# A change to a kernel

A Trainium2 kernel in raw Bass. Each change is traced through the code before it is run; then its result is given, and at the end why.

## The inputs

From the reference program:

~~~python
kernel_name = 'mk_hybrid_d1_jaxref_r8_6378d1'
~~~

The reference program's inputs, by name, type and shape:

~~~text
L0_attn_a_x: float32 [2, 1024, 512]
L0_attn_a_bv_q: float32 [4, 128]
L0_attn_a_bv_k: float32 [4, 128]
L0_attn_a_bv_v: float32 [4, 128]
L0_attn_b_Wqkv: float32 [512, 544]
L0_attn_b_Wo: float32 [512, 512]
L0_ffn_weight: float32 [512, 512]
L0_ffn_bias: float32 [512]
L0_ffn_gate_w: float32 [8, 512]
L0_ffn_in_channel_scale: float32 [8, 512]
L0_ffn_out_channel_scale: float32 [8, 512]
~~~

## The kernel

This version passes the check below. Parts that the changes do not touch are left out, as marked.

~~~python
from contextlib import ExitStack
import numpy as np
import concourse.bass as bass
import concourse.mybir as mybir
F32 = mybir.dt.float32
F32R = mybir.dt.float32r
BF16 = mybir.dt.bfloat16
ALU = mybir.AluOpType
ACT = mybir.ActivationFunctionType
AX = mybir.AxisListType
B, T, D = 2, 1024, 512
P = 128
NT = T // P
KT = D // P
CH = 512
NC = T // CH
TPC = CH // P
HA = 4
HB, DH = 32, 16
HP = P // 2
G = HB // 2
GQ = 4
QR = 32
E = 8
EPS = 1e-5
NEG = -1e30
R_SLOPE, R_OFF, R_MAX = 3 * DH, 3 * DH + 2, 3 * DH + 4
NFIX = HP - R_SLOPE
NQS = 3
RS = 64
NPAIR = 3
NPB = 6
WORK = 2 * HA * T + 4 * TPC * CH + KT * CH
NKST = sum(2 * P * (a + 1) for a in range(NT // 2))
# ... lines 35 to 41 stand in the diff
    units, events, count = [], [], {"act": 0, "dve": 0}
    def unit(who, kind, *args):
        count[who] += 1
        units.append(dict(kind=kind, args=args, who=who, order=count[who], k=len(units), slot=len(units) % NPAIR))
        events.append(("unit", units[-1]))
    def step(kind, *args):
        events.append((kind,) + args)
    def norm(b, l, c, stats=TPC):
        for t in range(TPC * (c + 1) - stats, TPC * (c + 1)):
            step("stats", b, l, t)
        step("norm", b, l, c)
    def turn(b, l, c):
        for t in range(TPC * c, TPC * (c + 1), 2):
            unit("act", "turn", b, l, t)
    def outs(b, f, *tiles):
        for t in tiles:
            unit("dve", "out", b, f, t)
            if f == 1 and t % 2 == 1:
                step("store", b, t - 1)
    def head(b):
# ... lines 62 to 128 stand in the diff
                    step("stack", b, 2)
                if e[1] == "mt" and e[2] == MOVE_BEHIND:
# ... lines 131 to 148 stand in the diff
        outs(b, 1, *range(TPC, NT))
    return units, events
def softmax_events():
    groups = [(qt, half, kt) for qt in range(NT) for half in range(2) for kt in range(qt + 1)]
    extra = [[] for _ in groups]
    at, room_left = len(groups), 0
    first = []
    for qt in reversed(range(NT)):
        start = qt * (qt + 1) - LEAD
        if at > start:
            at, room_left = start, MAX_RATE
        us = [("mt", qt)] + [("max", qt, c, g) for c in reversed(range(qt // TPC + 1)) for g in reversed(range(G))]
        for u in us:
            if room_left == 0:
                at, room_left = at - 1, MAX_RATE
# ... lines 164 to 170 stand in the diff
        ev.append(("unit", "exp", qt, half, kt, 0))
        ev += ahead[:1]
        ev.append(("unit", "exp", qt, half, kt, 1))
        ev += ahead[1:2]
        waiting.append((qt, half, kt))
        if len(waiting) > LAG:
            q2, h2, k2 = waiting.pop(0)
            ev.append(("pv", q2, h2, k2))
            ev += after(q2, h2, k2)
        ev += ahead[2:]
# ... lines 181 to 187 stand in the diff
    return [("late", 1, ("unit", "ot", qt, half))] + ([("late", 2, ("unit", "tt", qt)), ("late", 3, ("unit", "wo", qt))] if half == 1 else [])
def put_off(ev):
    out, late = [], []
    for e in ev:
        if e[0] == "late":
            late.append([e[1], e[2]])
            continue
        out.append(e)
        if e[0] == "pv":
            for x in late:
                x[0] -= 1
            out += [x[1] for x in late if x[0] <= 0]
            late = [x for x in late if x[0] > 0]
    return out + [x[1] for x in late]
def build(nc, x_in, bv_q, bv_k, bv_v, wqkv_in, wo_in, w_in, bias_in, gate_in, ics_in, ocs_in, cq_in, ramp_in, out):
    units, events = plan()
    with ExitStack() as ctx:
# ... lines 205 to 208 left out
        def sem(name):
            return ctx.enter_context(nc.semaphore(name))
        x = sb("x", [P, NT, D])
        xnT = sb("xnT", [P, KT, T])
        h_split = sb("h_split", [P, 2, KT, CH], F32R)
        h_hi, h_lo = h_split[:, 0, :, :], h_split[:, 1, :, :]
        with nc.sbuf_tensor("xn", [P, NT, D], F32) as xn:
            pass
        qT_hi = sb("qT_hi", [P, NC, KT, CH], F32R)
        with nc.sbuf_tensor("work", [P, WORK], F32) as work:
            pass
        with nc.sbuf_tensor("before_early", [P, WORK - KT * CH], F32):
            with nc.sbuf_tensor("q_early", [P, KT, CH], F32R) as q_early:
                pass
# ... lines 223 to 228 stand in the diff
        wk = sb("wk", [P, KT, 2, HP])
        wo = sb("wo", [P, KT, D])
        wT = sb("wT", [P, KT, D], F32R)
        narrow = sb("narrow", [P, T + 2 * D], F32R)
        rT = narrow[0:RS, 0:T]
        scales = narrow[0:RS, T:T + 2 * D].rearrange("r (a n) -> r a n", a=2)
        gateT = sb("gateT", [P, KT, E])
        bias_bc = sb("bias_bc", [P, D])
        vbc = sb("vbc", [P, D])
        wqk = sb("wqk", [P, HA])
        cq = narrow[P - 4 * NFIX:P, :].rearrange("r (g q) -> r g q", q=P)
# ... lines 240 to 242 left out
        ones1 = sb("ones1", [1, P])
        ident = sb("ident", [P, P])
# ... lines 245 to 258 left out
        rt_hi = sb("rt_hi", [P, NT, E], F32R)
        rstk = sb("rstk", [P, NT, RS])
        vb = sb("vb", [P, NT, QR])
        mx = sb("mx", [P, 2, 2, HB])
        nmx = sb("nmx", [P, 2, HB])
# ... lines 264 to 269 stand in the diff
            v = work[:, at:at + n]
# ... lines 271 to 297 stand in the diff
        attT = xnT[:, 2, CH:T]
        att = xnT[:, 3, CH:T]
        pair = [psum(f"pair{i}", [P, 2, CH]) for i in range(NPAIR)]
        aux = [psum(f"aux{i}", [P, CH]) for i in range(2)]
        w_in_sem = sem("w_in_sem")
        x_loaded = [sem(f"x_loaded{i}") for i in range(NT // 2)]
        bind_loaded = sem("bind_loaded")
        small_loaded = sem("small_loaded")
        big_loaded = sem("big_loaded")
        scales_loaded = sem("scales_loaded")
        cq_loaded = sem("cq_loaded")
        cq_ready = sem("cq_ready")
        scales_step = sem("scales_step")
        stored = [sem(f"stored{i}") for i in range(NT // 2)]
        const_ready = sem("const_ready")
# ... lines 313 to 318 stand in the diff
        act_took = sem("act_took")
        dve_took = sem("dve_took")
        took = {"act": act_took, "dve": dve_took}
        ln_stats = sem("ln_stats")
# ... lines 323 to 325 left out
        xn_ready = sem("xn_ready")
        va_ready = sem("va_ready")
        qT_ready = sem("qT_ready")
        aw_masked = sem("aw_masked")
        av_done = sem("av_done")
        xa_added = sem("xa_added")
        biased = sem("biased")
# ... lines 333 to 337 left out
        os_ready = sem("os_ready")
        xf_added = sem("xf_added")
        keys_step = sem("keys_step")
        qT_split = sem("qT_split")
        kst_ready = sem("kst_ready")
        halves_zeroed = sem("halves_zeroed")
        stack_moved = [sem(f"stack_moved{i}") for i in range(NT // 2)]
        max_split = sem("max_split")
        max_ready = sem("max_ready")
        max_moved = [sem(f"max_moved{i}") for i in range(2)]
        pv_done = sem("pv_done")
        ot_ready = sem("ot_ready")
        rec_ready = sem("rec_ready")
        block = ctx.enter_context(nc.Block())
        LN = 4
        def took_at(u):
            return took[u["who"]], u["order"]
        unit_of = {(u["kind"],) + u["args"]: u for u in units}
        def turned(b, l, t):
            return took_at(unit_of["turn", b, l, t - t % 2])
        def norm_T(l, c):
            return xnT_early if (l, c) == (1, 0) else xnT[:, :, c * CH:(c + 1) * CH]
        def norm_index(b, l, c):
            return (LN * b + l) * NC + c
        def ffn_index(b, f, c):
            return (2 * b + f) * NC + c
        def tile_index(b, f, t):
            return (2 * b + f) * NT + t
        def last_max(b, qt):
            return unit_of["max", b, qt, qt // TPC, G - 1]
        def last_exp(b, qt):
            return unit_of["exp", b, qt, 1, qt, 1]
        exp_list = {b: [u for u in units if u["kind"] == "exp" and u["args"][0] == b] for b in range(B)}
        exp_index = {u["k"]: n for b in range(B) for n, u in enumerate(exp_list[b])}
        PV_PER = sum(2 * (q + 1) for q in range(NT))
        MASKS = TPC
        def pv_index(b, qt, half, kt):
            return b * PV_PER + qt * (qt + 1) + half * (qt + 1) + kt
        def diag_widths(c, i):
            return max(i * P - c * CH, 0)
        @block.sync
        def _(eng):
            xv = x_in.rearrange("b (t p) d -> b p t d", p=P)
            ov = out.rearrange("b (t p) d -> b p t d", p=P)
# ... lines 382 to 388 stand in the diff
                    r = j * HP + R_SLOPE
                    for i in range(2):
                        at = (2 * i + j) * NFIX
                        eng.dma_start(qs_words[r:r + NFIX, a % NQS, :, i * P:(i + 1) * P],
                                      cq[at:at + NFIX, :, :].bitcast(F32)).then_inc(stack_moved[a], 16)
                lo = a % 2 * 2 * P
# ... lines 395 to 424 left out
        def _(eng):
# ... lines 426 to 447 left out
            eng.memset(scale_raw, 0.0).then_inc(pads_ready, 1)
            def pad_weights():
                eng.wait_ge(big_loaded, 16 * 11)
                for j in range(2):
                    for part in range(3):
                        eng.tensor_copy(wk[:, :, j, part * DH:(part + 1) * DH], wqkv[:, :, HB * DH:HB * DH + DH]
                                        ).then_inc(pads_ready, 1)
            def after_norm(b, l, c):
                n = norm_index(b, l, c)
                mine = slice(TPC * c, TPC * (c + 1))
                eng.wait_ge(ln_var, n + 1)
# ... lines 459 to 479 stand in the diff
            def stack_keys(b, c):
                eng.wait_ge(keys_step, 4 * (b * NC + c + 1))
                for a in (2 * c, 2 * c + 1):
                    n_k = 2 * P * (a + 1)
                    for j in range(2):
                        r = j * HP
                        eng.tensor_tensor(kst[a][r:r + HP, j, :], keys[r:r + HP, 0:n_k], ramp[r:r + HP, T - n_k:T],
                                          ALU.add).then_inc(kst_ready, 1)
# ... lines 488 to 495 stand in the diff
                    stack_keys(*e[1]["args"])
        @block.scalar
        def _(eng):
# ... lines 499 to 501 left out
            eng.dma_start(gate[:, :], gate_in).then_inc(small_loaded, 16)
            eng.dma_start(bias1[:, :], bias_in.rearrange("(a n) -> a n", a=1)).then_inc(small_loaded, 16)
# ... lines 504 to 509 left out
            for kt in range(KT):
                for half in range(2):
                    w = wqkv[:, kt, 0:HB * DH].rearrange("p (m h n) -> p m h n", m=KT, h=2)
                    eng.dma_start(w[:, :, half, :],
                                  wqkv_in[kt * P:(kt + 1) * P, half * D // 2:(half + 1) * D // 2]
                                  .rearrange("p (m n) -> p m n", m=KT)).then_inc(big_loaded, 16)
            eng.dma_start(wqkv[:, :, HB * DH:], wqkv_in.rearrange("(k p) n -> p k n", p=P)[:, :, HB * DH:]
# ... lines 517 to 525 stand in the diff
                    eng.wait_ge(*took_at(unit_of["logits", b, f, c]))
                    eng.activation(lexp[:, mine, :], lsub[:, mine, :], ACT.Exp).then_inc(exp_ready, 1)
                if e[0] != "unit":
# ... lines 529 to 533 left out
                if kind == "turn":
                    _, l, t = args
                    at = t % TPC * P
                    eng.activation(norm_T(l, t // TPC)[:, :, at:at + 2 * P], bank[:, :, :].rearrange("p a (b q) -> p (a b) q", b=2),
                                   ACT.Copy).then_inc(act_took, 1)
                elif kind == "sig":
                    b, m, i = args
                    c = m // HA
# ... lines 542 to 552 stand in the diff
                elif kind == "ins":
                    b, f, c, kp = args
                    eng.wait_ge(*took_at(u))
                    if c >= 1 and kp == 0:
                        eng.wait_ge(filled, unit_of["out", b, f, TPC * c - 1]["k"] + 1)
                    eng.activation(h_hi[:, 2 * kp:2 * kp + 2, :], hf[c][:, kp, :, :], ACT.Copy).then_inc(hi_ready, 1)
                elif kind == "out":
                    b, f, t = args
                    if t % TPC >= 2:
# ... lines 562 to 569 stand in the diff
                                   scale=float(DH) ** -0.5).then_inc(act_took, 1)
                elif kind == "v":
                    b, c = args
                    eng.activation(vb[:, TPC * c:TPC * (c + 1), 0:DH],
                                   bank[:, 0, 0:TPC * DH].rearrange("p (t d) -> p t d", d=DH), ACT.Copy
                                   ).then_inc(act_took, 1)
# ... lines 576 to 587 left out
        def _(eng):
            def room(u):
                if u["k"] >= NPAIR:
                    eng.wait_ge(*took_at(units[u["k"] - NPAIR]))
            eng.wait_ge(const_ready, 11)
            eng.wait_ge(bind_step, 7)
            eng.transpose(aux[0][:, 0:HA], qks[:, :], ident[0:HA, 0:HA]).then_inc(setup_pe, 1)
# ... lines 595 to 612 stand in the diff
                eng.wait_ge(*took_at(unit_of["sig", b, m, TPC * (c + 1) - 2]))
                eng.wait_ge(aw_masked, MASKS * (n + 1))
# ... lines 615 to 624 stand in the diff
                if kt == 0 and qt * 2 + half >= 2:
                    eng.wait_ge(ot_ready, (b * NT + qt) * 2 + half - 1)
                for gp in range(2):
                    u = unit_of["exp", b, qt, half, kt, gp]
                    eng.wait_ge(*took_at(u))
                    for i in range(2):
                        j = 2 * gp + i
                        mm = eng.matmul(aux[half][j * QR:(j + 1) * QR, :], vb[:, kt, :],
# ... lines 633 to 635 left out
            for e in events:
                if e[0] == "weigh":
                    weigh(*e[1:])
                if e[0] == "pv":
                    pv(*e[1:])
                if e[0] != "unit":
                    continue
                u = e[1]
# ... lines 644 to 650 stand in the diff
                        for kt in range(KT):
                            at = (kt % 2 * 2 + t - t0) * P
                            mm = eng.transpose(bank[:, kt // 2, at:at + P], xn[:, t, kt * P:(kt + 1) * P], ident[:, :])
                elif kind == "sig":
                    _, m, i0 = args
                    c, h = divmod(m, HA)
                    eng.wait_ge(qT_ready, (b * NC + c) * HA + h + 1)
                    for i in (i0, i0 + 1):
                        w = diag_widths(c, i)
                        mm = eng.matmul(bank[:, i - i0, w:CH], xnT[:, h, i * P:(i + 1) * P],
                                        qT[:, h, c * CH + w:(c + 1) * CH], start=True, stop=True)
                elif kind == "logits":
                    _, f, c = args
# ... lines 664 to 674 left out
                elif kind == "ins":
                    _, f, c, kp = args
                    eng.wait_ge(*took_at(unit_of["rT", b, f, c]))
                    for i in range(2):
                        k = 2 * kp + i
                        mm = eng.matmul(bank[:, i, :], scales[:, 0, k * P:(k + 1) * P], rT[:, c * CH:(c + 1) * CH],
                                        start=True, stop=True)
                elif kind == "out":
                    _, f, t = args
                    eng.wait_ge(lo_ready, 2 * ffn_index(b, f, t // TPC) + 2)
                    eng.matmul(bank[:, 1, :], rT[:, t * P:(t + 1) * P], scales[:, 1, :], start=True, stop=True)
                    parts = [(h, kt) for h in (h_hi, h_lo) for kt in range(KT)]
                    for m, (h, kt) in enumerate(parts):
# ... lines 688 to 701 stand in the diff
                        mm = eng.matmul(bank[:, 0, :], wk[:, kt, :, :].rearrange("p j d -> p (j d)"),
                                        xnT[:, kt, c * CH:(c + 1) * CH], start=(kt == 0), stop=(kt == KT - 1))
                elif kind == "v":
                    _, c = args
                    for t in range(TPC):
                        tile = TPC * c + t
                        for kt in range(KT):
                            mm = eng.matmul(bank[:, 0, t * DH:(t + 1) * DH], xnT[:, kt, tile * P:(tile + 1) * P],
# ... lines 710 to 750 left out
                elif kind == "tt":
                    _, qt = args
                    eng.wait_ge(*took_at(unit_of["ot", b, qt, 1]))
                    for kt in range(KT):
                        mm = eng.transpose(bank[:, 0, kt * P:(kt + 1) * P], att[:, kt * P:(kt + 1) * P], ident[:, :])
                elif kind == "wo":
                    _, qt = args
                    eng.wait_ge(*took_at(unit_of["tt", b, qt]))
                    for kt in range(KT):
                        mm = eng.matmul(bank[:, 0, :], attT[:, kt * P:(kt + 1) * P], wo[:, kt, :],
                                        start=(kt == 0), stop=(kt == KT - 1))
# ... lines 762 to 769 stand in the diff
            eng.wait_ge(bind_step, 2)
            eng.tensor_scalar(alpham[:, :], alpha[:, :], 1.0 / P, None, ALU.mult).then_inc(bind_step, 1)
            eng.wait_ge(bind_step, 3)
            eng.scalar_tensor_tensor(out=hard[:, :, :], in0=bsg[:, :, :], scalar=-1.0,
                                     in1=alpham[:, :].unsqueeze(2).to_broadcast([HA, 3, P]),
                                     op0=ALU.add, op1=ALU.mult).then_inc(bind_step, 1)
            eng.wait_ge(bind_step, 4)
            eng.tensor_tensor(bdf[:, :, :], hard[:, :, :], bv[:, :, :], ALU.subtract).then_inc(bind_step, 1)
# ... lines 778 to 780 left out
            eng.scalar_tensor_tensor(out=qks[:, :], in0=bnd[:, 0, :], scalar=4.0 * float(P) ** -0.5,
                                     in1=bnd[:, 1, :], op0=ALU.mult, op1=ALU.mult).then_inc(bind_step, 1)
            eng.wait_ge(setup_pe, 1)
# ... lines 784 to 805 stand in the diff
                elif l == 1:
                    eng.wait_ge(xa_added, b * HA * NC + HA * (t // TPC + 1))
                elif l == 2:
                    eng.wait_ge(xf_added, tile_index(b, 0, t) + 1)
                else:
                    eng.wait_ge(*took_at(unit_of["wo", b, t]))
            def norm(b, l, c):
                n = norm_index(b, l, c)
                tiles = range(TPC * c, TPC * (c + 1))
                mine = slice(TPC * c, TPC * (c + 1))
                for t in tiles:
                    eng.wait_ge(ln_stats, n * TPC + t % TPC + 1)
                    eng.bn_aggr(mv[:, t, :], st[:, t, :]).then_inc(ln_aggr, 1)
                eng.wait_ge(ln_aggr, (n + 1) * TPC)
                eng.tensor_scalar(ve[:, mine], mv[:, mine, 1], EPS, None, ALU.add).then_inc(ln_var, 1)
                if l == 3:
                    for a in (2 * c, 2 * c + 1):
                        eng.wait_ge(stack_moved[a], 16 * 28 * (b + 1))
                eng.wait_ge(ln_rstd, n + 1)
                for t in tiles:
                    eng.tensor_scalar(xn[:, t, :], x[:, t, :], mv[:, t, 0:1], rstd[:, t:t + 1],
                                      ALU.subtract, ALU.mult).then_inc(xn_ready, 1)
            def route(b, f, c):
# ... lines 829 to 841 left out
                both = [P, TPC, 2, E]
                hi = rt_hi[:, mine, :].bitcast(F32).unsqueeze(2).to_broadcast(both)
                eng.tensor_copy(places[:, :, :, 0:E], hi).then_inc(soft_step, 1)
# ... lines 845 to 850 stand in the diff
                    eng.bn_stats(st[:, t, :], x[:, t, :]).then_inc(ln_stats, 1)
                elif e[0] == "norm":
                    norm(*e[1:])
                elif e[0] == "qT":
                    _, b, c = e
# ... lines 856 to 869 left out
                elif e[0] == "pv":
                    _, b, qt, half, kt = e
                    if kt == qt:
                        eng.wait_ge(pv_done, pv_index(b, qt, half, kt) + 1)
                        if qt > 0:
                            eng.wait_ge(filled, unit_of["ot", b, qt - 1, half]["k"] + 1)
                        eng.tensor_copy(otS[:, half, :], aux[half][:, :]).then_inc(ot_ready, 1)
                if e[0] != "unit":
                    continue
# ... lines 879 to 887 stand in the diff
                    eng.tensor_reduce(lmax[:, mine], lg, AX.X, ALU.max).then_inc(soft_step, 1)
                    eng.wait_ge(soft_step, 6 * ffn_index(b, f, c) + 1)
                    eng.tensor_tensor(lsub[:, mine, :], lg, lmax[:, mine].unsqueeze(2).to_broadcast([P, TPC, E]),
                                      ALU.subtract).then_inc(dve_took, 1)
                elif kind == "ins":
                    _, f, c, kp = args
# ... lines 894 to 896 left out
                    eng.tensor_tensor(hf[c][:, kp, :, :], bank[:, :, :],
                                      norm_T(2 * f + 1, c)[:, 2 * kp:2 * kp + 2, :], ALU.mult).then_inc(dve_took, 1)
                    eng.wait_ge(hi_ready, 2 * ffn_index(b, f, c) + kp + 1)
                    eng.tensor_tensor(h_lo[:, 2 * kp:2 * kp + 2, :], hf[c][:, kp, :, :],
                                      h_hi[:, 2 * kp:2 * kp + 2, :].bitcast(F32), ALU.subtract).then_inc(lo_ready, 1)
                elif kind == "out":
                    _, f, t = args
                    n = tile_index(b, f, t)
                    o = osb[t // TPC][:, t % 2, :]
                    eng.wait_ge(os_ready, n + 1)
                    eng.tensor_tensor(o, bank[:, 0, :], o, ALU.mult).then_inc(dve_took, 1)
                    eng.wait_ge(*took_at(u))
# ... lines 909 to 918 stand in the diff
                    cols = slice(c * CH, (c + 1) * CH)
                    eng.wait_ge(*took_at(u))
                    for n, r in enumerate((QR, HP + QR)):
                        eng.tensor_copy(kst[-1][r:r + DH, n, cols], keys[r:r + DH, cols]).then_inc(keys_step, 1)
                        eng.wait_ge(keys_step, 4 * (b * NC + c) + 2 * n + 1)
                        eng.tensor_tensor(keys[r:r + DH, cols], keys[r:r + DH, cols],
                                          kst[-1][r:r + DH, n, cols].bitcast(F32), ALU.subtract).then_inc(keys_step, 1)
                elif kind == "max":
                    _, qt, c, g = args
# ... lines 928 to 970 left out
    cq = np.zeros((2, 2, NFIX, G, P), np.float32)
# ... lines 972 to 982 left out
    cq = cq.reshape(4 * NFIX, G, P)
# ... lines 984 to 986 left out
def kernel(**inputs):
# ... lines 988 to 991 left out
    cq, ramp = constants()
    arrays["slope_rows_dram"], arrays["position_rows_dram"] = cq, ramp
    args = [nc.dram_tensor(n, a.shape, mybir.dt.from_np(a.dtype), kind="ExternalInput").ap() for n, a in arrays.items()]
# ... lines 995 to 998 left out
~~~

## The check

Each version is built for the chip and then run in the instruction-level simulator with its race detector on. The run must end, and the outputs must be finite and agree with the reference within bounds. A version can fail by a data race, a semaphore race, a deadlock, NaN or inf, wrong values, a read of memory that it has not written, or a refusal by the build. The simulator fills memory that was never written with NaN and refuses most reads of bytes that still belong to an earlier tile.

## Change 1, to the kernel above

~~~diff
--- before.py
+++ after.py
@@ -35,7 +35,8 @@
 LEAD = 4
 MAX_RATE = 3
 MOVE_BEHIND = 4
-TAIL_AT = 54
+FIRST = 4
+TAIL_AT = 50
 KEYS_AT = 3
 LAG = 2
 def plan():
@@ -62,67 +63,67 @@
         norm(b, 0, 0)
         turn(b, 0, 0)
         step("qT", b, 0)
-    def attn_a(b, first, last):
+    def attn_a(b, first, last, *between):
+        between = list(between)
         for m in range(first, last):
             c = m // HA
             for i in range(0, TPC * (c + 1), 2):
                 unit("act", "sig", b, m, i)
+                if between:
+                    between.pop(0)()
             if m >= 1:
                 step("weigh", b, m - 1)
     head(0)
+    step("va", 0, 0)
+    attn_a(0, 0, 1)
     norm(0, 0, 1)
-    attn_a(0, 0, 1)
+    step("va", 0, 1)
+    attn_a(0, 1, 2)
+    unit("dve", "small", 0)
+    step("channel_scales")
+    step("sign")
     for b in range(B):
-        attn_a(b, 1, 2)
         if b > 0:
             norm(b, 0, 1)
+            step("va", b, 1)
         attn_a(b, 2, 3)
         turn(b, 0, 1)
         step("qT", b, 1)
-        attn_a(b, 3, HA + 1)
+        attn_a(b, 3, HA)
+        if b == 0:
+            unit("dve", "wT", 0, 0)
+            unit("dve", "wT", 0, 1)
+            step("halves")
+        attn_a(b, HA, HA + 1)
         norm(b, 1, 0)
         attn_a(b, HA + 1, HA + 2)
         turn(b, 1, 0)
         unit("dve", "logits", b, 0, 0)
-        step("soft", b, 0, 0)
-        attn_a(b, HA + 2, HA + 3)
-        unit("act", "rT", b, 0, 0)
-        unit("dve", "ins", b, 0, 0, 0)
-        unit("dve", "ins", b, 0, 0, 1)
-        attn_a(b, HA + 3, NC * HA)
-        outs(b, 0, 0, 1)
+        attn_a(b, HA + 2, HA + 3, lambda: step("soft", b, 0, 0), lambda: unit("act", "rT", b, 0, 0),
+               lambda: unit("dve", "ins", b, 0, 0, 0), lambda: unit("dve", "ins", b, 0, 0, 1))
+        attn_a(b, HA + 3, NC * HA, *[lambda t=t: outs(b, 0, t) for t in range(TPC)])
+        norm(b, 2, 0)
         step("weigh", b, NC * HA - 1)
         norm(b, 1, 1)
-        outs(b, 0, 2, 3)
+        turn(b, 2, 0)
+        unit("dve", "q", b, 0, 0)
         turn(b, 1, 1)
         unit("dve", "logits", b, 0, 1)
+        unit("dve", "q", b, 0, 1)
         step("soft", b, 0, 1)
-        norm(b, 2, 0)
+        unit("dve", "q", b, 0, 2)
         unit("act", "rT", b, 0, 1)
+        unit("dve", "q", b, 0, 3)
+        step("stack", b, 0)
+        step("stack", b, 1)
         unit("dve", "ins", b, 0, 1, 0)
         unit("dve", "ins", b, 0, 1, 1)
-        turn(b, 2, 0)
-        unit("dve", "q", b, 0, 0)
-        unit("dve", "q", b, 0, 1)
-        step("stack", b, 0)
-        step("stack", b, 1)
+        unit("act", "k", b, 0)
+        unit("act", "v", b, 0)
         outs(b, 0, *range(TPC, NT))
         norm(b, 2, 1)
-        unit("act", "k", b, 0)
-        unit("act", "v", b, 0)
-        turn(b, 2, 1)
-        unit("dve", "q", b, 1, 0)
-        unit("dve", "q", b, 1, 1)
-        unit("act", "k", b, 1)
-        unit("act", "v", b, 1)
-        tail = [lambda: norm(b, 3, 0), lambda: turn(b, 3, 0), lambda: unit("dve", "logits", b, 1, 0),
-                lambda: step("soft", b, 1, 0), lambda: step("stats", b, 3, TPC),
-                lambda: unit("act", "rT", b, 1, 0),
-                lambda: unit("dve", "ins", b, 1, 0, 0), lambda: unit("dve", "ins", b, 1, 0, 1),
-                lambda: outs(b, 1, 0), lambda: outs(b, 1, 1),
-                lambda: step("stats", b, 3, TPC + 1), lambda: outs(b, 1, 2), lambda: outs(b, 1, 3)]
-        group = 0
-        for e in softmax_events():
+        first, rest = softmax_events()
+        def softmax(e):
             if e[0] == "unit":
                 unit("act" if e[1] == "exp" else "dve", e[1], b, *e[2:])
                 if e[1] == "mt" and e[2] == 1:
@@ -131,18 +132,46 @@
                     step("stack", b, 3)
             else:
                 step(e[0], b, *e[1:])
+        def some(n):
+            for e in first[:n]:
+                softmax(e)
+            del first[:n]
+        some(FIRST)
+        turn(b, 2, 1)
+        for k in range(KT):
+            unit("dve", "q", b, 1, k)
+            some(FIRST)
+        unit("act", "k", b, 1)
+        some(FIRST)
+        unit("act", "v", b, 1)
+        some(len(first))
+        tail = [lambda: norm(b, 3, 0), lambda: turn(b, 3, 0), lambda: unit("dve", "logits", b, 1, 0),
+                lambda: step("soft", b, 1, 0), lambda: step("stats", b, 3, TPC),
+                lambda: unit("act", "rT", b, 1, 0),
+                lambda: unit("dve", "ins", b, 1, 0, 0), lambda: unit("dve", "ins", b, 1, 0, 1),
+                lambda: outs(b, 1, 0), lambda: outs(b, 1, 1),
+                lambda: step("stats", b, 3, TPC + 1), lambda: outs(b, 1, 2), lambda: outs(b, 1, 3)]
+        if b + 1 < B:
+            tail += [lambda: None, lambda: None, lambda: norm(b + 1, 0, 0), lambda: None, lambda: None,
+                     lambda: turn(b + 1, 0, 0), lambda: step("qT", b + 1, 0)]
+        group = 0
+        for e in rest:
+            softmax(e)
+            if e[0] == "pv":
                 group += 1
                 if group > TAIL_AT and tail:
                     tail.pop(0)()
+            if e == ("unit", "ot", NT - 1, 1) and b + 1 < B:
+                assert not tail
+                step("va", b + 1, 0)
+                attn_a(b + 1, 0, 1)
         assert not tail
         norm(b, 3, 1, TPC - 2)
         if b + 1 < B:
-            head(b + 1)
+            attn_a(b + 1, 1, 2)
         turn(b, 3, 1)
         unit("dve", "logits", b, 1, 1)
         step("soft", b, 1, 1)
-        if b + 1 < B:
-            attn_a(b + 1, 0, 1)
         unit("act", "rT", b, 1, 1)
         unit("dve", "ins", b, 1, 1, 0)
         unit("dve", "ins", b, 1, 1, 1)
@@ -164,7 +193,7 @@
             (extra[at] if at >= 0 else first).insert(0, ("unit",) + u)
             if u[0] == "max":
                 room_left -= 1
-    ev = first
+    ev = []
     waiting = []
     for n, (qt, half, kt) in enumerate(groups):
         ahead = extra[n]
@@ -181,7 +210,7 @@
     for q2, h2, k2 in waiting:
         ev.append(("pv", q2, h2, k2))
         ev += after(q2, h2, k2)
-    return put_off(ev)
+    return first, put_off(ev)
 def after(qt, half, kt):
     if kt < qt:
         return []
@@ -223,6 +252,8 @@
         qT_lo = [q_early, h_lo]
         qs = sb("qs", [P, NQS, G, 2 * P], F32R)
         pb = sb("pb", [P, NPB, 2, CH])
+        with nc.sbuf_tensor("signs", [P, 2, KT, D], F32) as signs:
+            pass
         kst_all = sb("kst_all", [P, 2, NKST], F32R)
         qs_words = qs[:, :, :, :].bitcast(F32)
         wqkv = sb("wqkv", [P, KT, HB * DH + 2 * DH])
@@ -264,6 +295,8 @@
         mT_hi = sb("mT_hi", [HB, 2, P], F32R)
         mT_lo = sb("mT_lo", [HB, 2, P], F32R)
         rec = sb("rec", [P, 2, HB // 2])
+        NQS_WORDS = G * 2 * P
+        assert NQS_WORDS == HA * T == 2 * TPC * CH
         def area(at, *shape):
             n = int(np.prod(shape))
             names = "abcd"[:len(shape)]
@@ -271,27 +304,25 @@
             if len(shape) > 1:
                 v = v.rearrange(f"p ({' '.join(names)}) -> p {' '.join(names)}", **dict(zip(names[1:], shape[1:])))
             return v
-        qT = area(0, HA, T)
-        aw = area(HA * T, 2, 2 * TPC, CH)
-        va = area(HA * T + 2 * 2 * TPC * CH, NT, D)
+        qT = area(NQS_WORDS, HA, T)
+        aw = [area(2 * NQS_WORDS, 2 * TPC, CH), area(0, 2 * TPC, CH)]
+        va = area(3 * NQS_WORDS, NT, D)
         in_xn = xn[:, TPC:2 * TPC, :].rearrange("p (a b) n -> p a b n", a=2)
-        hf = [in_xn, area(HA * T + TPC * CH, 2, 2, CH)]
-        osb = [xn[:, 0:2, :], area(HA * T + 3 * TPC * CH, 2, D)]
+        hf = [in_xn, area(2 * NQS_WORDS + TPC * CH, 2, 2, CH)]
+        osb = [xn[:, 0:2, :], area(TPC * CH, 2, D)]
         xnT_early = area(2 * HA * T + 4 * TPC * CH, KT, CH)
-        wraw = area(0, KT, D)
-        wsg = area(KT * D, KT, D)
-        at = 2 * KT * D
+        wraw, wsg = signs[:, 0, :, :], signs[:, 1, :, :]
+        at = 2 * NQS_WORDS
         bv, hard, bsg, bdf, bnd = (area(at + 3 * P * i, 3, P)[0:HA] for i in range(5))
         at += 15 * P
         qks = area(at, P)[0:HA]
         sel = area(at + P, HA, P)[0:HA]
-        gate = area(at + P + D, D)[0:E]
-        bias1 = area(at + P + 2 * D, D)[0:1]
-        scale_raw = area(at + P + 3 * D, 2, D)[0:RS]
-        scale_lo = area(at + P + 5 * D, 2, D)[0:RS]
-        at += 2 * D
-        cq_raw = area(at + P + 5 * D, G, P)[P - 4 * NFIX:P]
-        assert at + P + 5 * D + G * P <= WORK
+        at = 2 * NQS_WORDS + 2 * TPC * CH - 2 * D
+        gate = area(at, D)[0:E]
+        bias1 = area(at + D, D)[0:1]
+        scale_raw = area(TPC * CH, 2, D)[0:RS]
+        scale_lo = area(TPC * CH + 2 * D, 2, D)[0:RS]
+        cq_raw = area(WORK - G * P, G, P)[P - 4 * NFIX:P]
         kst = [kst_all[:, :, P * a * (a + 1):P * (a + 1) * (a + 2)] for a in range(NT // 2)]
         keys = pb[:, KEYS_AT, :, :].rearrange("p a b -> p (a b)")
         otS = xnT[:, 0:2, CH:T]
@@ -313,6 +344,7 @@
         bind_step = sem("bind_step")
         setup_pe = sem("setup_pe")
         setup_out = sem("setup_out")
+        bias_copied = sem("bias_copied")
         sign_ready = sem("sign_ready")
         pads_ready = sem("pads_ready")
         filled = sem("filled")
@@ -382,7 +414,7 @@
             def move_stack(b, a):
                 if b == 0 and a == 0:
                     eng.wait_ge(cq_ready, 1)
-                eng.wait_ge(*took_at(unit_of["q", b, a // 2, 1]))
+                eng.wait_ge(*took_at(unit_of["q", b, a // 2, KT - 1]))
                 if a >= NQS:
                     eng.wait_ge(filled, last_exp(b, 2 * (a - NQS) + 1)["k"] + 1)
                 for j in range(2):
@@ -459,21 +491,24 @@
                 eng.tensor_tensor(rstd[:, mine], ve[:, mine], neghalf[:, mine], ALU.pow).then_inc(ln_rstd, 1)
                 for t in range(TPC):
                     tile = TPC * c + t
-                    if l == 0:
-                        eng.wait_ge(setup_out, 2)
-                        eng.wait_ge(xn_ready, n * TPC + t + 1)
-                        eng.tensor_tensor(va[:, tile, :], xn[:, tile, :], vbc[:, :], ALU.mult).then_inc(va_ready, 1)
                     if l in (1, 3):
-                        eng.wait_ge(setup_out, 3)
+                        eng.wait_ge(bias_copied, 1)
                         eng.wait_ge(xn_ready, n * TPC + t + 1)
                         eng.tensor_tensor(x[:, tile, :], x[:, tile, :], bias_bc[:, :], ALU.add).then_inc(biased, 1)
+            def stage_a_values(b, c):
+                eng.wait_ge(setup_out, 2)
+                if b > 0 and c == 0:
+                    eng.wait_ge(pv_done, b * PV_PER)
+                for t in range(TPC * c, TPC * (c + 1)):
+                    eng.wait_ge(xn_ready, norm_index(b, 0, 0) * TPC + t + 1)
+                    eng.tensor_tensor(va[:, t, :], xn[:, t, :], vbc[:, :], ALU.mult).then_inc(va_ready, 1)
             def mask(u):
                 b, m, i0 = u["args"]
                 c = m // HA
                 for i in (i0, i0 + 1):
                     if i >= TPC * c:
                         w = diag_widths(c, i)
-                        blk = aw[:, m % 2, i, w:w + P]
+                        blk = aw[m % 2][:, i, w:w + P]
                         eng.wait_ge(*took_at(u))
                         eng.affine_select(out=blk, in_=blk, compare_op=ALU.is_ge, fill=0.0, base=0,
                                           pattern=[[1, P]], channel_multiplier=-1).then_inc(aw_masked, 1)
@@ -488,8 +523,17 @@
             for e in events:
                 if e[0] == "norm":
                     after_norm(*e[1:])
-                    if e[1:] == (0, 0, 1):
+                elif e[0] == "va":
+                    stage_a_values(*e[1:])
+                    if e[1:] == (0, 1):
                         pad_weights()
+                elif e[0] == "halves":
+                    eng.wait_ge(*took_at(unit_of["wT", 0, 1]))
+                    eng.wait_ge(aw_masked, MASKS * HA)
+                    eng.memset(kst_all[HP:P, 0, :].bitcast(F32), 0.0).then_inc(halves_zeroed, 1)
+                    eng.wait_ge(halves_zeroed, 1)
+                    eng.memset(kst_all[0:HP, 1, :].bitcast(F32), 0.0).then_inc(halves_zeroed, 1)
+                    eng.wait_ge(halves_zeroed, 2)
                 elif e[0] == "unit" and e[1]["kind"] == "sig":
                     mask(e[1])
                 elif e[0] == "unit" and e[1]["kind"] == "k":
@@ -517,9 +561,10 @@
                           ).then_inc(big_loaded, 16)
             eng.dma_start(wo[:, :, :], wo_in.rearrange("(k p) n -> p k n", p=P)).then_inc(big_loaded, 16)
             eng.dma_start(ramp[:, :], ramp_in).then_inc(big_loaded, 16)
-            eng.wait_ge(w_in_sem, 16)
-            eng.activation(wsg, wraw, ACT.Sign).then_inc(sign_ready, 1)
             for e in events:
+                if e[0] == "sign":
+                    eng.wait_ge(w_in_sem, 16)
+                    eng.activation(wsg, wraw, ACT.Sign).then_inc(sign_ready, 1)
                 if e[0] == "soft":
                     _, b, f, c = e
                     mine = slice(TPC * c, TPC * (c + 1))
@@ -542,11 +587,11 @@
                     if m >= 2 and i == 0:
                         eng.wait_ge(av_done, b * HA * NC + m - 1)
                     if i + 1 < TPC * c:
-                        eng.activation(aw[:, m % 2, i:i + 2, :], bank[:, :, :], ACT.Sigmoid).then_inc(act_took, 1)
+                        eng.activation(aw[m % 2][:, i:i + 2, :], bank[:, :, :], ACT.Sigmoid).then_inc(act_took, 1)
                     else:
                         w0, w1 = diag_widths(c, i), diag_widths(c, i + 1)
-                        eng.activation(aw[:, m % 2, i, w0:CH], bank[:, 0, w0:CH], ACT.Sigmoid)
-                        eng.activation(aw[:, m % 2, i + 1, w1:CH], bank[:, 1, w1:CH], ACT.Sigmoid).then_inc(act_took, 1)
+                        eng.activation(aw[m % 2][:, i, w0:CH], bank[:, 0, w0:CH], ACT.Sigmoid)
+                        eng.activation(aw[m % 2][:, i + 1, w1:CH], bank[:, 1, w1:CH], ACT.Sigmoid).then_inc(act_took, 1)
                 elif kind == "rT":
                     c = args[2]
                     eng.activation(rT[:, c * CH:(c + 1) * CH], bank[0:RS, 0, :], ACT.Copy).then_inc(act_took, 1)
@@ -562,8 +607,8 @@
                         eng.wait_ge(xf_added, tile_index(b, f, t - 2) + 1)
                     eng.activation(osb[t // TPC][:, t % 2, :], bank[:, 1, :], ACT.Copy).then_inc(os_ready, 1)
                 elif kind == "q":
-                    b, c, kp = args
-                    eng.activation(qT_hi[:, c, 2 * kp:2 * kp + 2, :], bank[:, :, :], ACT.Copy).then_inc(qT_split, 1)
+                    b, c, k = args
+                    eng.activation(qT_hi[:, c, k, :], bank[:, 0, :], ACT.Copy).then_inc(qT_split, 1)
                 elif kind == "k":
                     b, c = args
                     eng.activation(keys[:, c * CH:(c + 1) * CH], bank[:, 0, :], ACT.Copy,
@@ -595,18 +640,6 @@
             for h in range(HA):
                 mm = eng.matmul(aux[1][:, h * P:(h + 1) * P], sel[:, h, :], bnd[:, 2, :], start=True, stop=True)
             mm.then_inc(setup_pe, 1)
-            eng.wait_ge(small_loaded, 32)
-            eng.matmul(pair[0][:, 0, :], ones1[:, :], bias1[:, :], start=True, stop=True).then_inc(setup_pe, 1)
-            for kt in range(KT):
-                mm = eng.transpose(pair[0][:, 1, kt * E:(kt + 1) * E], gate[:, kt * P:(kt + 1) * P], ident[0:E, 0:E])
-            mm.then_inc(setup_pe, 1)
-            eng.wait_ge(sign_ready, 1)
-            for kt in range(KT):
-                for o in range(KT):
-                    mm = eng.transpose(pair[1 + kt // 2][:, kt % 2, o * P:(o + 1) * P], wsg[:, o, kt * P:(kt + 1) * P],
-                                       ident[:, :])
-                mm.then_inc(setup_pe, 1)
-            eng.wait_ge(setup_out, 4 + KT)
             def weigh(b, m):
                 c, h = divmod(m, HA)
                 n = b * HA * NC + m
@@ -615,10 +648,12 @@
                 eng.wait_ge(va_ready, NT * b + TPC * (c + 1))
                 if m >= 2:
                     eng.wait_ge(xa_added, n - 1)
+                elif b > 0:
+                    eng.wait_ge(ot_ready, 2 * NT * b)
                 for t in range(TPC * c, TPC * c + TPC):
                     lo = (t - TPC * c) * P
                     for i in range(t + 1):
-                        mm = eng.matmul(aux[n % 2][:, lo:lo + P], aw[:, m % 2, i, lo:lo + P],
+                        mm = eng.matmul(aux[n % 2][:, lo:lo + P], aw[m % 2][:, i, lo:lo + P],
                                         va[:, i, h * P:(h + 1) * P], start=(i == 0), stop=(i == t))
                 mm.then_inc(av_done, 1)
             def pv(b, qt, half, kt):
@@ -644,7 +679,20 @@
                 kind, args, bank = u["kind"], u["args"], pair[u["slot"]]
                 b = args[0]
                 room(u)
-                if kind == "turn":
+                if kind == "small":
+                    eng.wait_ge(small_loaded, 32)
+                    eng.matmul(bank[:, 0, :], ones1[:, :], bias1[:, :], start=True, stop=True)
+                    for kt in range(KT):
+                        mm = eng.transpose(bank[:, 1, kt * E:(kt + 1) * E], gate[:, kt * P:(kt + 1) * P],
+                                           ident[0:E, 0:E])
+                elif kind == "wT":
+                    _, kp = args
+                    eng.wait_ge(sign_ready, 1)
+                    for kt in (2 * kp, 2 * kp + 1):
+                        for o in range(KT):
+                            mm = eng.transpose(bank[:, kt % 2, o * P:(o + 1) * P], wsg[:, o, kt * P:(kt + 1) * P],
+                                               ident[:, :])
+                elif kind == "turn":
                     _, l, t0 = args
                     for t in (t0, t0 + 1):
                         eng.wait_ge(xn_ready, (LN * b + l) * NT + t + 1)
@@ -688,14 +736,12 @@
                         mm = eng.matmul(bank[:, 0, :], h[:, kt, t % TPC * P:(t % TPC + 1) * P], wT[:, kt, :],
                                         start=(m == 0), stop=(m == len(parts) - 1))
                 elif kind == "q":
-                    _, c, kp = args
+                    _, c, k = args
                     eng.wait_ge(pads_ready, 11)
                     eng.wait_ge(*turned(b, 2, TPC * c + TPC - 1))
-                    for i in range(2):
-                        m = (2 * kp + i) * P
-                        for kt in range(KT):
-                            mm = eng.matmul(bank[:, i, :], wqkv[:, kt, m:m + P], xnT[:, kt, c * CH:(c + 1) * CH],
-                                            start=(kt == 0), stop=(kt == KT - 1))
+                    for kt in range(KT):
+                        mm = eng.matmul(bank[:, 0, :], wqkv[:, kt, k * P:(k + 1) * P], xnT[:, kt, c * CH:(c + 1) * CH],
+                                        start=(kt == 0), stop=(kt == KT - 1))
                 elif kind == "k":
                     _, c = args
                     for kt in range(KT):
@@ -762,8 +808,6 @@
                 mm.then_inc(filled, 1)
         @block.vector
         def _(eng):
-            eng.memset(kst_all[HP:P, 0, :].bitcast(F32), 0.0).then_inc(halves_zeroed, 1)
-            eng.memset(kst_all[0:HP, 1, :].bitcast(F32), 0.0).then_inc(halves_zeroed, 1)
             eng.wait_ge(bind_loaded, 48)
             eng.tensor_reduce(alpha[:, :], bv[:, :, :], AX.X, ALU.add, apply_absolute_value=True).then_inc(bind_step, 1)
             eng.tensor_scalar(bsg[:, :, :], bv[:, :, :], 0.0, 2.0, ALU.is_ge, ALU.mult).then_inc(bind_step, 1)
@@ -784,22 +828,16 @@
             eng.tensor_copy(wqk[:, :], aux[0][:, 0:HA]).then_inc(setup_out, 1)
             eng.wait_ge(setup_pe, 2)
             eng.tensor_copy(vbc[:, :], aux[1][:, :]).then_inc(setup_out, 1)
-            eng.wait_ge(setup_pe, 4)
-            eng.tensor_copy(bias_bc[:, :], pair[0][:, 0, :]).then_inc(setup_out, 1)
-            eng.tensor_copy(gateT[:, :, :], pair[0][:, 1, 0:KT * E].rearrange("p (k e) -> p k e", e=E)
-                            ).then_inc(setup_out, 1)
-            for kt in range(KT):
-                eng.wait_ge(setup_pe, 5 + kt)
-                eng.tensor_copy(wT[:, kt, :], pair[1 + kt // 2][:, kt % 2, :]).then_inc(setup_out, 1)
-            eng.wait_ge(scales_loaded, 128)
-            eng.tensor_copy(scales[:, :, :], scale_raw).then_inc(scales_step, 1)
-            eng.wait_ge(cq_loaded, 16)
-            eng.tensor_copy(cq[:, :, :], cq_raw).then_inc(cq_ready, 1)
-            eng.wait_ge(scales_step, 1)
-            eng.tensor_tensor(scale_lo[QR:RS], scale_raw[QR:RS], scales[QR:RS, :, :].bitcast(F32), ALU.subtract
-                              ).then_inc(scales_step, 1)
-            eng.wait_ge(scales_step, 2)
-            eng.tensor_copy(scales[QR:RS, :, :], scale_lo[QR:RS]).then_inc(scales_step, 1)
+            def channel_scales():
+                eng.wait_ge(scales_loaded, 128)
+                eng.tensor_copy(scales[:, :, :], scale_raw).then_inc(scales_step, 1)
+                eng.wait_ge(cq_loaded, 16)
+                eng.tensor_copy(cq[:, :, :], cq_raw).then_inc(cq_ready, 1)
+                eng.wait_ge(scales_step, 1)
+                eng.tensor_tensor(scale_lo[QR:RS], scale_raw[QR:RS], scales[QR:RS, :, :].bitcast(F32), ALU.subtract
+                                  ).then_inc(scales_step, 1)
+                eng.wait_ge(scales_step, 2)
+                eng.tensor_copy(scales[QR:RS, :, :], scale_lo[QR:RS]).then_inc(scales_step, 1)
             def tile_ready(b, l, t):
                 if l == 0:
                     eng.wait_ge(x_loaded[t // 2], 16 * (b + 1))
@@ -845,6 +883,8 @@
                 eng.tensor_tensor(places[:, :, :, E:2 * E], rt[:, mine, :].unsqueeze(2).to_broadcast(both), hi,
                                   ALU.subtract).then_inc(soft_step, 1)
             for e in events:
+                if e[0] == "channel_scales":
+                    channel_scales()
                 if e[0] == "stats":
                     _, b, l, t = e
                     tile_ready(b, l, t)
@@ -879,9 +919,16 @@
                 u = e[1]
                 kind, args, bank = u["kind"], u["args"], pair[u["slot"]]
                 b = args[0]
-                if kind in ("logits", "ins", "max", "mt", "ot", "tt", "wo"):
+                if kind in ("small", "wT", "logits", "ins", "max", "mt", "ot", "tt", "wo"):
                     eng.wait_ge(filled, u["k"] + 1)
-                if kind == "logits":
+                if kind == "small":
+                    eng.tensor_copy(bias_bc[:, :], bank[:, 0, :]).then_inc(bias_copied, 1)
+                    eng.tensor_copy(gateT[:, :, :], bank[:, 1, 0:KT * E].rearrange("p (k e) -> p k e", e=E)
+                                    ).then_inc(dve_took, 1)
+                elif kind == "wT":
+                    _, kp = args
+                    eng.tensor_copy(wT[:, 2 * kp:2 * kp + 2, :], bank[:, :, :]).then_inc(dve_took, 1)
+                elif kind == "logits":
                     _, f, c = args
                     mine = slice(TPC * c, TPC * (c + 1))
                     lg = bank[:, 0, 0:TPC * E].rearrange("p (t e) -> p t e", e=E)
@@ -909,10 +956,9 @@
                     eng.wait_ge(biased, n + 1)
                     eng.tensor_tensor(x[:, t, :], o, x[:, t, :], ALU.add).then_inc(xf_added, 1)
                 elif kind == "q":
-                    _, c, kp = args
-                    eng.wait_ge(qT_split, (b * NC + c) * 2 + kp + 1)
-                    eng.tensor_tensor(qT_lo[c][:, 2 * kp:2 * kp + 2, :], bank[:, :, :],
-                                      qT_hi[:, c, 2 * kp:2 * kp + 2, :].bitcast(F32), ALU.subtract
+                    _, c, k = args
+                    eng.wait_ge(qT_split, (b * NC + c) * KT + k + 1)
+                    eng.tensor_tensor(qT_lo[c][:, k, :], bank[:, 0, :], qT_hi[:, c, k, :].bitcast(F32), ALU.subtract
                                       ).then_inc(dve_took, 1)
                 elif kind == "k":
                     _, c = args
~~~

### Trace

1. The diff in order.
- Constants: `FIRST = 4`, `TAIL_AT` 54 to 50.
- `plan()`: new events "va", "channel_scales", "sign" and "halves"; new units "small" and "wT"; "q" split into four per chunk; stacks 0 and 1 moved ahead of the second "ins" pair; part of batch 1's head placed inside batch 0's tail.
- `softmax_events` returns two lists.
- `signs` allocated where `kst_all` lies.
- `qT`, `aw`, `hf[1]`, `osb[1]` and the setup areas moved inside `work`.
- Semaphore `bias_copied` added.
- `move_stack` waits for q unit KT-1.
- gpsimd: `stage_a_values`, and the halves memsets taken over from vector.
- scalar: Sign at an event, per-half `aw`, per-k q.
- tensor: setup matmuls become units, and weigh gets an `ot_ready` wait.
- vector: `channel_scales` as an event, copies for small and wT, q per k.

2. Addresses in fp32 words per partition, counted from the start of `work`.
- WORK = 8192 + 8192 + 2048 = 18432.
- `work` and the `before_early`/`q_early` pair are released before `qs` is allocated, so `qs` starts at word 0. It is 3 × 16 × 256 = 12288 words: slot 0 is 0..4096, slot 1 is 4096..8192, slot 2 is 8192..12288.
- `pb` is 12288..18432, and `keys` (pb 3) is 15360..16384.
- New areas: `aw[1]` 0..4096, `qT` 4096..8192, `aw[0]` 8192..12288, `va` 12288..16384, `xnT_early` and `q_early` 16384..18432, `hf[1]` 10240..12288.
- `osb[1] = area(TPC * CH, 2, D)` is 2048..3072, which lies inside qs slot 0.
- The assert holds: 16·256 = 4·1024 = 2·4·512 = 4096.

3. Setup areas. Do the new "va" writes reach `cq_raw`? `area(WORK - G * P, G, P)` is 2048 words, 16384..18432. `va` ends at 16384, so they are disjoint. `xnT_early` shares those bytes, but the scalar engine writes it only after the (1,0) norm, which vector does after `channel_scales` in its own stream. `scale_raw` 2048..3072 and `scale_lo` 3072..4096 lie in the upper half of `aw[1]`. Head m=1 writes only i < 4, words 0..2048, and the sig units of m=5 wait for `qT_ready` of chunk 1, which vector raises after `channel_scales`. Closed.

4. Binding areas: bv to sel fill 8192..10752, under `aw[0]`. The first sig, m=0, is written by the scalar engine after `filled`, which tensor increments after its setup matmuls on `qks`, `sel` and `bnd`. Matmuls complete in program order (the Trainium skill, TensorE page). Vector's reads of bv to bnd feed those matmuls. `gate` and `bias1` at 11264..12288 are in the upper half of `aw[0]`, first touched at m=4, after "small". Closed.

5. `signs` takes 4096 words of the 5120 in `kst_all`. Who zeroes kst while wsg is still read? "halves" waits for `took_at(unit_of["wT", 0, 1])`, after both wT units, before the memsets. `MASKS * HA` = 16 equals the masks for m = 0..3, which gpsimd has already issued at that event. The reads by wT finish before their fill increments. No cycle: tensor's wT waits for `sign_ready` and, in `room`, for an earlier unit to be taken, and Sign stands earlier in the scalar stream. Closed.

6. Removed waits: tensor no longer waits for `setup_out` 4 + KT. Is `aux[1]` overwritten by weigh 1 before the `vbc` copy? Weigh waits `va_ready`, and `stage_a_values` waits `setup_out` 2 first. Pair banks are guarded by `room`. `bias_bc` is guarded by `bias_copied`. Closed.

7. q counts: `qT_split` rises once per k, and vector waits (b·2 + c)·4 + k + 1: for b=0, c=0 that is 1..4, for c=1 it is 5..8, for b=1, c=1, k=3 it is 16. Consistent. `move_stack(b, 0)` now waits for q unit 3, the last.

8. Order in the plan for b=0: q (0,0..3), `step("stack", b, 0)`, `step("stack", b, 1)`, ins (0,1,0), ins (0,1,1), k, v, then `outs(b, 0, *range(TPC, NT))`. Does a DMA of stack 0 meet anything live in slot 0?
- `aw[1]`: last used by m=7, whose weigh precedes turn (2,0) and q on tensor. Safe.
- `qT` in slot 1: its last use is sig 7, also earlier. Safe for stack 1.
- `hf[1]`, written by ins after the stacks: slot 2, which stack 2 takes only later. Safe.
- `osb[1]`: slot 0, words 2048..3072, written by out tiles 4..7, which come after stack 0.

9. That last item against the lines. Sync writes `eng.dma_start(qs_words[r:r + NFIX, a % NQS, :, i * P:(i + 1) * P], ...)`. With a=0, r = 48 and 112 and i = 0, 1, this covers partitions 48..63 and 112..127 over all 16 g of slot 0, so words 0..4096. The `:` over G includes g = 8..11, words 2048..3072. Its shown waits are `cq_ready`, q unit (0,0,3), and `filled` only when a >= 3. None names an out unit.

10. Scalar for out tile 4 does `eng.activation(osb[t // TPC][:, t % 2, :], bank[:, 1, :], ACT.Copy)`, which is `osb[1][:, 0, :]`, words 2048..2560 on all 128 partitions; tile 5 takes 2560..3072. Vector then multiplies in place in the same bytes. Is there a wait on `stack_moved[0]` in between? The printed wait in this branch is on `xf_added`, and only for t % 4 >= 2. The printed `stack_moved` wait on vector is in norm with `l == 3`, well after these outs. PE's reader of `qs` also comes later, and the softmax needs slot 0 intact.

11. Could the order be closed indirectly? The DMA may start once q (0,0,3) is taken, while out 4 depends on rT, ins and the h splits, none of which reads slot 0. The Trainium skill's DMA page says the landing of data is known only through its completion semaphore, and nothing on the out path waits for it. In the passing code `osb[1]` was 4096 + 6144 = 10240..11264, in slot 2, which stacks 0 and 1 do not touch. The new address loses that. Even with the DMA landed first, the activation overwrites rows of `qs` that the pv stage needs, so values would be wrong as well.

12. Second half, f=1: outs 4..7 at 2048..3072 sit beside batch 1's m=1 in `aw[1]` words 0..2048. Disjoint. `hf[1]` sits above m=0's part of `aw[0]`. This explains the chosen address but does not help f=0.

13. Weighing: setup and unit counts close. The overlap of stack 0's DMA into slot 0 with the out writes to `osb[1]` exists in batch 0 on every schedule, with no printed wait between them. The detector should report it before any value comparison; wrong values would follow otherwise. The forecast is a data race.

Verdict before the run: it fails with a data race (chance of passing: 6 in 100).

### Result

The version deadlocked.

~~~text
DeadlockException: Deadlock detected!
simulate(): machine quiescent with 46 timeline(s) still parked — deadlock:
  core 0 I-2497: parked on SemWait { wait: SyncWait { sync_type: semaphore, id: 130, ant_name: Some("xn_ready"), wait_mode: sem_ge_imm, wait_value: Some(17), wait_reg: None }, receive_overhead_ns: 29 }
  core 0 I-542: parked on SemWait { wait: SyncWait { sync_type: semaphore, id: 128, ant_name: Some("ln_var"), wait_mode: sem_ge_imm, wait_value: Some(5), wait_reg: None }, receive_overhead_ns: 35 }
[cut]
~~~

## Trying a fix

The message is cut; two of its 46 parked waits are shown. `xn_ready` 17 is tensor's turn (0,2) at t=0: 2 * 8 + 0 + 1. `ln_var` 5 is gpsimd's `after_norm` (0,2,0), index 4. Both need vector's norm. The change puts `norm(b, 2, 0)` before `norm(b, 1, 1)`, so only 12 + 4 = 16 stats exist when vector waits for `ln_stats` 17, and the missing ones stand later in its own stream. `norm(b + 1, 0, 0)` before `norm(b, 3, 1, TPC - 2)` repeats the slip: 28 + 2 + 4 = 34 stats against 36. A repair must count norms and stats in plan order at every user; moving the norms back would undo the new schedule. Separately, trace steps 8 to 11 are right that `osb[1]` overlaps stack 0; words 14336..15360 of `va` are free for both f.

~~~diff
--- before.py
+++ after.py
@@ -310,5 +310,5 @@
         in_xn = xn[:, TPC:2 * TPC, :].rearrange("p (a b) n -> p a b n", a=2)
         hf = [in_xn, area(2 * NQS_WORDS + TPC * CH, 2, 2, CH)]
-        osb = [xn[:, 0:2, :], area(TPC * CH, 2, D)]
+        osb = [xn[:, 0:2, :], area(3 * NQS_WORDS + TPC * D, 2, D)]
         xnT_early = area(2 * HA * T + 4 * TPC * CH, KT, CH)
         wraw, wsg = signs[:, 0, :, :], signs[:, 1, :, :]
@@ -390,6 +390,8 @@
         def norm_T(l, c):
             return xnT_early if (l, c) == (1, 0) else xnT[:, :, c * CH:(c + 1) * CH]
+        norm_order = {e[1:]: n for n, e in enumerate([e for e in events if e[0] == "norm"])}
+        stats_at = {e[1:]: n + 1 for n, e in enumerate([e for e in events if e[0] == "stats"])}
         def norm_index(b, l, c):
-            return (LN * b + l) * NC + c
+            return norm_order[b, l, c]
         def ffn_index(b, f, c):
             return (2 * b + f) * NC + c
@@ -501,5 +503,5 @@
                     eng.wait_ge(pv_done, b * PV_PER)
                 for t in range(TPC * c, TPC * (c + 1)):
-                    eng.wait_ge(xn_ready, norm_index(b, 0, 0) * TPC + t + 1)
+                    eng.wait_ge(xn_ready, norm_index(b, 0, c) * TPC + t % TPC + 1)
                     eng.tensor_tensor(va[:, t, :], xn[:, t, :], vbc[:, :], ALU.mult).then_inc(va_ready, 1)
             def mask(u):
@@ -696,5 +698,5 @@
                     _, l, t0 = args
                     for t in (t0, t0 + 1):
-                        eng.wait_ge(xn_ready, (LN * b + l) * NT + t + 1)
+                        eng.wait_ge(xn_ready, norm_index(b, l, t // TPC) * TPC + t % TPC + 1)
                         for kt in range(KT):
                             at = (kt % 2 * 2 + t - t0) * P
@@ -853,5 +855,5 @@
                 mine = slice(TPC * c, TPC * (c + 1))
                 for t in tiles:
-                    eng.wait_ge(ln_stats, n * TPC + t % TPC + 1)
+                    eng.wait_ge(ln_stats, stats_at[b, l, t])
                     eng.bn_aggr(mv[:, t, :], st[:, t, :]).then_inc(ln_aggr, 1)
                 eng.wait_ge(ln_aggr, (n + 1) * TPC)
~~~

Every norm semaphore now counts in the order in which vector meets the events, so neither reordered norm waits for a later one. `osb[1]` becomes words 14336..15360: weigh 7 has finished with `va` before outs 4..7 at f=0, `keys` starts at 15360, and at f=1 the next `va` write waits for a norm behind the outs. The risk is a left-out wait that still uses the old formula, or another area or order fault that the deadlock hid. Chance of passing: 68 in 100.

The patched version failed with a data race.

~~~text
RaceCondition: Serialization hazard (Pool instruction with Q7 core 4 reading SBUF partitions 64-79 then Pool instruction with Q7 core 0 reading SBUF partitions 64-79): the earlier instruction is Pool instruction #82 and engine Pool is only synchronized with Pool instructions through #78 when the current instruction issues; two Q7 cores both reading, or both writing, the same 16 SBUF partitions at the same time can corrupt data and hang the Pool engine (seen on trn2 hardware). Make the Pool engine wait for the earlier instruction's completion before it issues the current one.
Earlier instruction:
I-556 :  PL TensorTensor wait:S[xn_ready]>=20 out=[dt.float32@x_set+3584:[[4096, 128], [1, 512]]] in=[dt.float32@x_set+3584:[[4096, 128], [1, 512]], dt.float32@bias_bc_set:[[512, 128], [1, 512]]] op=AluOpType.add  update:S[biased]++1
Current instruction:
[cut]
~~~

### A second try, on top of the first

The first try's deadlock is gone, and another fault that it hid shows. Pool #82 is the add of `bias_bc` to tile 7 of `x`: offset 3584 is 7 * 512, and `xn_ready` 20 is 4 * 4 + 4 for norm (0,1,1). The current instruction is cut; likely it is `stack_keys` at r = 64, where core 0 serves partitions 64-79, which core 4 serves in the add. The change put k (b,0) before outs 4..7, whose `biased` waits formerly stood on the path to `keys_step`. Now that path knows only the pow of norm (1,1), #78; the adds are #79 to #82. Pool must wait for `biased` 8, or 24 in batch 1. The same slip follows: the pow of norm (2,1) comes after these r = 64 adds unwaited, so `stack_keys` must end by waiting for its `kst_ready` count.

~~~diff
--- before.py
+++ after.py
@@ -517,4 +517,5 @@
             def stack_keys(b, c):
                 eng.wait_ge(keys_step, 4 * (b * NC + c + 1))
+                eng.wait_ge(biased, tile_index(b, 0, NT - 1) + 1)
                 for a in (2 * c, 2 * c + 1):
                     n_k = 2 * P * (a + 1)
@@ -523,4 +524,5 @@
                         eng.tensor_tensor(kst[a][r:r + HP, j, :], keys[r:r + HP, 0:n_k], ramp[r:r + HP, T - n_k:T],
                                           ALU.add).then_inc(kst_ready, 1)
+                eng.wait_ge(kst_ready, 4 * (b * NC + c + 1))
             for e in events:
                 if e[0] == "norm":
~~~

Both waits are for Pool instructions already issued in its own stream, so they add no cycle. `biased` stands at 8 or 24 when either k unit of a batch arrives, and `kst_ready` rises by four per call. Before k (b,1), `keys_step` already covers the pow of norm (2,1) through vector's `ln_rstd` wait. The risk left is an overlap later in the run, above all where batch 1's head enters batch 0's tail. Chance of passing: 72 in 100.

The patched version passed the check.

The run confirms the plan-order counts, the new `osb[1]` place and the Pool waits together; no hunk was tested alone, and the patched version was not run on a chip. It cures the faults: each wait orders real accesses. The plan of the change is kept; given up is only the overlap of the adds of `stack_keys` with the Pool work just before and just after them. That the cut instruction is `stack_keys` was a guess at the cut part.

## Why change 1 failed

A wait for a count names an increment only by its position, so its value must follow the order of the increments. `return (LN * b + l) * NC + c` did so while the plan ran its norms in index order, which protected these lines. For Pool, the message asks for a wait on the completion of the earlier instruction where two cores both read, or both write, the same 16 partitions. Before the change the `biased` waits of the outs ahead of k supplied it. A chip would hang on the first fault too: the Trainium skill's page on debugging hangs lists unsatisfiable semaphore waits as a cause.

The trace in hindsight. No step visited the norm order. Step 8 left `norm(b, 2, 0)` and `norm(b, 1, 1)` out of its list, step 7 recounted only `qT_split`, and step 13 then claimed that "setup and unit counts close". Writing the values of `norm_index` in plan order, 0, 1, 2, 4, 3, would have shown it, and the batch boundary likewise: index 8 before 7.

Step 8 did list k ahead of outs 4..7, but no step asked which wait of vector had ordered Pool's bias adds before the adds of `stack_keys` at partition 64.

The race of steps 8 to 11 is sound on the printed lines, but no run showed it. In the failing version the q units that release stack 0 follow the blocked turn on tensor, so its DMA never starts, and calling it the first failure in step 13 was wrong. The first try moved `osb[1]` before any run could reach it. Step 11 also names the wrong reader of `qs`: the reuse wait of `move_stack`, on `filled` for `last_exp`, shows that the matmuls of the exp units read it, not the pv stage.

To carry over. When a plan reorders events whose semaphore targets come from a closed index formula, list the new event order beside the formula's values and check the first wait whose index runs ahead of the increments issued so far. Then check which orderings inside one engine's stream rested on a wait that has moved.
